# A change to a kernel

A Trainium2 kernel in Tile. Each change is traced through the code before it is run; then its result is given, and at the end why.

## The inputs

The reference program's inputs, by name, type and shape:

~~~text
x: float32 [4, 512, 128]
ctx_1024: float32 [4, 77, 128]
condB_tau: float32 [4]
fside_BxS2_0: float32 [4, 77]
condB_pt: float32 [4]
_lenS2: int32 [4]
L0_xcond_Wq: float32 [128, 128]
L0_xcond_bq: float32 [128]
L0_xcond_Wk: float32 [128, 128]
L0_xcond_bk: float32 [128]
L0_xcond_Wv: float32 [128, 128]
L0_xcond_bv: float32 [128]
L0_xcond_Wo: float32 [128, 128]
L0_xcond_bo: float32 [128]
L0_ffn_ln_gamma: float32 [128]
L0_ffn_ln_beta: float32 [128]
L0_ffn_Wr: float32 [8, 128]
L0_ffn_W12: float32 [8, 1024, 128]
L0_ffn_W3: float32 [8, 128, 512]
L1_xcond_Wq: float32 [128, 128]
L1_xcond_bq: float32 [128]
L1_xcond_Wk: float32 [128, 128]
L1_xcond_bk: float32 [128]
L1_xcond_Wv: float32 [128, 128]
L1_xcond_bv: float32 [128]
L1_xcond_Wo: float32 [128, 128]
L1_xcond_bo: float32 [128]
L1_ffn_w1: float32 [512, 128]
L1_ffn_conv_w: float32 [512, 1, 3]
L1_ffn_conv_b: float32 [512]
L1_ffn_w2: float32 [128, 512]
L2_xcond_W_a: float32 [128, 128]
L2_xcond_W_c: float32 [128, 256]
L2_ffn_Wqkv: float32 [6, 128, 3072]
L2_ffn_q_scale: float32 [6, 64]
L2_ffn_k_scale: float32 [6, 64]
L2_ffn_Wo: float32 [6, 1024, 128]
L2_ffn_ln_g: float32 [6, 128]
L2_ffn_ln_b: float32 [6, 128]
L2_ffn_W1: float32 [6, 128, 682]
L2_ffn_b1: float32 [6, 682]
L2_ffn_W2: float32 [6, 341, 128]
L2_ffn_b2: float32 [6, 128]
L3_xcond_Wq: float32 [128, 128]
L3_xcond_bq: float32 [128]
L3_xcond_Wk: float32 [128, 128]
L3_xcond_bk: float32 [128]
L3_xcond_Wv: float32 [128, 128]
L3_xcond_bv: float32 [128]
L3_xcond_Wo: float32 [128, 128]
L3_xcond_bo: float32 [128]
L3_ffn_Wg: float32 [8, 128]
L3_ffn_W1: float32 [8, 128, 512]
L3_ffn_b1: float32 [8, 512]
L3_ffn_W2: float32 [8, 512, 128]
L3_ffn_b2: float32 [8, 128]
~~~

## The kernel

This version passes the check below. Parts that the changes do not touch are left out, as marked.

~~~python
import math
from contextlib import ExitStack, contextmanager
import numpy as np
import concourse.bass as bass
import concourse.tile as tile
from concourse import mybir
from concourse._compat import with_exitstack
F32 = mybir.dt.float32
BF16 = mybir.dt.bfloat16
I32 = mybir.dt.int32
U32 = mybir.dt.uint32
AF = mybir.ActivationFunctionType
ALU = mybir.AluOpType
AX = mybir.AxisListType
B, S, D, SK = 4, 512, 128, 77
NT = S // 128
NTT = B * NT
H, DK = 16, 8
E, FF = 8, 512
NFC = FF // 128
DEPTH, LH, LD, WIN = 6, 16, 64, 32
INNER = LH * LD
DI = 341
# ... lines 24 to 29 left out
ROW = D + 2
CH_W = [128, 128, DI - 256]
C_ID, C_TRI, C_ONE = 0, 128, 256
# ... lines 33 to 44 left out
R_LG, R_LB, R_B2 = 8, 14, 20
R_E1 = 26
R_B1 = 58
N_ROWS = R_B1 + 36
def constants():
# ... lines 50 to 74 left out
    scale = base.astype(np.float64)[None, :] ** power.astype(np.float64)[:, None]
    scale = np.concatenate([scale, scale], -1)
# ... lines 77 to 103 left out
        self.t, self.taker, self.users, self.left, self.bank = None, None, [], 0, None
    def view(self, *shape, dtype=None):
        t = self.t if dtype is None else self.t.bitcast(dtype)
        v = t[: shape[0], : int(np.prod(shape[1:]))]
        if len(shape) == 3:
            v = v.rearrange("p (a b) -> p a b", b=shape[2])
        elif len(shape) == 4:
            v = v.rearrange("p (a b c) -> p a b c", b=shape[2], c=shape[3])
        return v
class Piece:
    def __init__(self, run, after, takes, uses, cost):
        self.run, self.after, self.takes, self.uses, self.cost = run, after, takes, uses, cost
        self.next, self.path, self.end = [], 0, None
class Plan:
# ... lines 118 to 121 left out
    def bank(self):
        return Slot()
    def buf(self, pool, shape, dtype, name, k=2):
        ring = self.rings.setdefault(name, [])
        ring.append(Slot(lambda: pool.tile(shape, dtype, name=name, bufs=k), ring, k))
        return ring[-1]
    def add(self, run, after=(), takes=(), uses=(), **cost):
        after = [p for p in after if p is not None]
        for s in takes:
            if s.ring is not None:
                i = s.ring.index(s)
                after += [s.ring[i - 1].taker] if i else []
                after += s.ring[i - s.k].users if i >= s.k else []
        for s in uses:
            after.append(s.taker)
        p = Piece(run, list(dict.fromkeys(after)), list(takes), list(uses), cost)
        for s in list(takes) + list(uses):
            s.users.append(p)
            s.left += 1
        for s in takes:
            s.taker = p
        for a in p.after:
            a.next.append(p)
        self.pieces.append(p)
        return p
    def run(self):
        for p in reversed(self.pieces):
            p.path = min(p.cost.values()) + max((n.path for n in p.next), default=0)
        clock = dict.fromkeys(self.engines, 0)
        free = dict.fromkeys(range(8), 0)
        waiting = {p: len(p.after) for p in self.pieces}
        ready = [p for p in self.pieces if not waiting[p]]
        while ready:
            best, reserved = None, 0
            for p in sorted(ready, key=lambda p: -p.path):
                start = max((a.end for a in p.after), default=0)
                n = sum(s.ring is None for s in p.takes)
                if n:
                    if len(free) - reserved < n:
                        reserved = max(reserved, n)
                        continue
                    start = max(start, sorted(free.values())[n - 1])
                    reserved = max(reserved, n)
                e = min(p.cost, key=lambda e: max(start, clock[e]) + p.cost[e])
                start = max(start, clock[e])
                if best is None or start < best[0]:
                    best = start, p, e
            if best is None:
                raise ValueError("no piece can start")
            start, p, e = best
            ready.remove(p)
            for s in p.takes:
                if s.ring is None:
                    s.bank = min(free, key=lambda k: free[k])
                    del free[s.bank]
                    s.t = self.new_bank(s.bank)
                else:
                    s.t = s.make()
            clock[e] = start + p.cost[e]
            p.end = clock[e] + self.LAG[e]
            p.run(self.engines[e])
            for s in p.takes + p.uses:
                s.left -= 1
                if not s.left and s.bank is not None:
                    free[s.bank] = max(q.end for q in s.users)
            for q in p.next:
                waiting[q] -= 1
                if not waiting[q]:
                    ready.append(q)
        if any(p.end is None for p in self.pieces):
            raise ValueError("pieces are left")
@with_exitstack
def tile_kernel(ctx: ExitStack, tc: tile.TileContext, A: dict, out: bass.AP):
    nc = tc.nc
    V, G, SC, PE, DMA = nc.vector, nc.gpsimd, nc.scalar, nc.tensor, nc.sync
    cpool = ctx.enter_context(tc.tile_pool(name="const", bufs=1))
    xpool = ctx.enter_context(tc.tile_pool(name="x", bufs=1))
    small = ctx.enter_context(tc.tile_pool(name="small", bufs=4))
    lnp = ctx.enter_context(tc.tile_pool(name="ln", bufs=2))
# ... lines 201 to 203 left out
    def banks():
        phases[0] += 1
        name = f"ps{phases[0]}"
        with tc.tile_pool(name=name, bufs=1, space=bass.MemoryType.PSUM) as p:
# ... lines 208 to 210 left out
        return homes["one"].tile([128, 512], F32, tag=f"b{k}", bufs=1, name=f"ps_{k}")
# ... lines 212 to 214 left out
        plan = Plan(engines, new_bank)
# ... lines 216 to 229 left out
    def p_tr(*shape):
        return psum(shape, "tr", 2)
# ... lines 232 to 239 left out
    def copy(e, dst, src):
        (e.copy if e is SC else e.tensor_copy)(dst, src)
# ... lines 242 to 245 left out
    ident = cst[:, C_ID : C_ID + 128]
# ... lines 247 to 250 left out
    def three_terms(dst, src, pool, shape, V=V):
# ... lines 252 to 283 left out
    XL = ["L0", "L1", "L3"]
# ... lines 285 to 291 left out
    with banks(), tc.tile_pool(name="prep", bufs=1) as prep:
# ... lines 293 to 321 left out
        t = p_tr(128, 4, D)
        for j in range(4):
            PE.transpose(t[:, j], wraw[:, j], ident)
        evac(wT[:, :4], t)
        t = p_tr(128, 8)
        PE.transpose(t, rows, ident[:8, :8])
        for a, z in ((0, 2), (6, 8)):
            V.tensor_copy(cols[:, a:z], t[:, a:z])
        t = p_tr(128, 2, E)
        for j in range(2):
            PE.transpose(t[:, j], rraw[:, j], ident[:E, :E])
        evac(wr, t)
    def later_weights(plan, pool):
        raw = [plan.buf(pool, [128, 8, D], F32, "raw12") for _ in range(3)]
        rows = plan.buf(pool, [N_ROWS, D], F32, "rows", 1)
        src = [A[f"{n}_xcond_W{m}"] for n in XL[1:] for m in "qkvo"]
        src += [A["L2_xcond_W_a"]] + [A["L2_xcond_W_c"][:, D * k : D * k + D] for k in range(2)]
        for g, r in enumerate(raw):
            bank, n = plan.bank(), min(4, NW - 4 - 4 * g)
            def load(e, g=g, r=r, n=n):
                for j in range(n):
                    e.dma_start(r.t[:, j], src[4 * g + j])
            def flip(e, r=r, n=n, bank=bank):
                for j in range(n):
                    e.transpose(bank.view(128, 4, D)[:, j], r.t[:, j], ident)
            def out(e, g=g, n=n, bank=bank):
                copy(e, wT[:, 4 * g + 4 : 4 * g + 4 + n], bank.view(128, 4, D)[:, :n])
            p = plan.add(load, takes=[r], Q=50 * n)
            p = plan.add(flip, [p], takes=[bank], uses=[r], PE=15 * n)
            plan.add(out, [p], uses=[bank], S=60, V=69)
        bank = plan.bank()
        def blank(e):
            e.memset(rows.t, 0.0)
        def load(e):
            rs = rows.t
            for i in (1, 2):
                vectors(e, rs, i)
            e.dma_start(rs[R_LG : R_LG + DEPTH], A["L2_ffn_ln_g"])
            e.dma_start(rs[R_LB : R_LB + DEPTH], A["L2_ffn_ln_b"])
            e.dma_start(rs[R_B2 : R_B2 + DEPTH], A["L2_ffn_b2"])
            e.dma_start(rs[R_E1 : R_E1 + 32], A["L3_ffn_b1"].rearrange("e (c p) -> (e c) p", p=128))
            for c in range(6):
                off, w = (c // 3) * DI + (c % 3) * 128, CH_W[c % 3]
                e.dma_start(
                    rs[R_B1 + c * DEPTH : R_B1 + (c + 1) * DEPTH, :w], A["L2_ffn_b1"][:, off : off + w]
                )
            e.dma_start(cst[:, C_TRIG:C_TOK], A["cst"][:, C_TRIG:C_TOK])
        def flip(e):
            e.transpose(bank.view(128, N_ROWS), rows.t, ident[:N_ROWS, :N_ROWS])
        def out(e):
            for a, z in ((2, 6), (8, N_ROWS)):
                copy(e, cols[:, a:z], bank.view(128, N_ROWS)[:, a:z])
        p = plan.add(blank, takes=[rows], G=30)
        p = plan.add(load, [p], uses=[rows], Q=500)
        p = plan.add(flip, [p], takes=[bank], uses=[rows], PE=20)
        plan.add(out, [p], uses=[bank], S=45, V=40)
    def col(r):
        return cols[:, r : r + 1]
    tables = ctx.enter_context(tc.tile_pool(name="tables", bufs=1, space=bass.MemoryType.DRAM))
    sent, back = [], []
    for i, cap in enumerate((CAP0, CAP3, CAP3)):
        n = -(-E * cap // 128)
        sent.append(tables.tile([128 * n, ROW], F32, name=f"sent{i}"))
    for i in range(2):
        back.append(tables.tile([2 * NTT * 128, D], F32, name=f"back{i}"))
    def clear(pool, i):
        t = pool.tile([128, NT, D], F32, name="xn")
# ... lines 389 to 400 left out
    def moments(src):
        st = small.tile([128, NT, 6], F32, name="ln_st")
        mv = small.tile([128, NT, 2], F32, name="ln_mv")
        for t in range(NT):
            V.bn_stats(st[:, t], src[:, t])
        for t in range(NT):
            V.bn_aggr(mv[:, t], st[:, t])
        rs = small.tile([128, NT], F32, name="ln_rs")
        G.tensor_scalar(rs, mv[:, :, 1], 1e-5, None, ALU.add)
        G.tensor_tensor(rs, rs, mhalf[:, :NT], ALU.pow)
        return mv, rs
    def layernorm(dst, src, found=None):
        mv, rs = found or moments(src)
        for t in range(NT):
# ... lines 415 to 427 stand in the diff
            if twice:
                e.tensor_scalar(rs.t, mv.t[:, :, 1], 1.0 + 1e-5, 1e-10, ALU.mult, ALU.add)
            else:
# ... lines 431 to 446 stand in the diff
        def transposes(e):
            s = src()
            for t in range(NT):
                e.transpose(bank.view(*shape, dtype=dtype)[:, t], s[:, t], ident if idt is None else idt)
        def out(e):
            (evacuate or copy)(e, dst.t, bank.view(*shape, dtype=dtype))
        p = plan.add(transposes, after, takes=[bank], PE=cost)
        if evacuate:
            return plan.add(out, [p], takes=[dst], uses=[bank], S=79), p
        return plan.add(out, [p], takes=[dst], uses=[bank], S=59, V=69), p
    def to_features(src):
        t = p_tr(128, NT, 128)
        for i in range(NT):
            PE.transpose(t[:, i], src[:, i], ident)
# ... lines 461 to 467 left out
    def open_cross(es):
        pool = es.enter_context(tc.tile_pool(name="cross", bufs=1))
        cross["vpad"] = pool.tile([SK, B, H // 4, 4, 32], F32, name="vpad")
        cross["onep"] = pool.tile([SK, 16, 32], F32, name="onep")
        cross["km"] = pool.tile([128, B, 4, SK], F32, name="km")
        cross["maxes"] = [pool.tile([128, NT, 4, 32], F32, name=f"maxes{j}") for j in range(2)]
        cross["blank"] = False
# ... lines 475 to 488 left out
    def context(plan, pool, i, after=()):
# ... lines 490 to 494 left out
        def keys(e):
            e.matmul(kb.view(128, B, SK), wk, ctxT, start=True, stop=True)
        def biased(e):
            for b in range(B):
                e.tensor_scalar(
                    kT.t[:, b], kb.view(128, B, SK)[:, b], col(R_BK[i]), tau[:, b : b + 1],
                    ALU.add, ALU.mult,
                )
        def values(e):
            r = slice(32 * i, 32 * i + 1)
# ... lines 505 to 508 left out
        p = plan.add(keys, after, takes=[kb], PE=60)
        k = plan.add(biased, [p], takes=[kT], uses=[kb], V=100)
        done = []
        for g in range(4):
            def masked(e, g=g):
                e.tensor_scalar(km[:, :, g], kT.t, cst[:, C_HM + g : C_HM + g + 1], None, ALU.mult)
            done.append(plan.add(masked, [k], uses=[kT], V=48, G=104))
        p = plan.add(values, after, takes=[vb], PE=180)
        for g in range(4):
            def spread(e, g=g):
                t = vb.view(SK, B, D).rearrange("p b (j g d) -> p b j g d", g=4, d=DK)
                copy(e, vpad[:, :, :, g, DK * g : DK * g + DK], t[:, :, :, g])
            done.append(plan.add(spread, [p] + blank[:1], uses=[vb], V=29, S=34))
        return done + blank[1:]
    def cross_attention(plan, wp, i, keys, start):
        wq, wo = wT[:, 4 * i], wT[:, 4 * i + 3]
        vpad, onep, km, maxes = (cross[n] for n in ("vpad", "onep", "km", "maxes"))
        quads = [slice(32 * j, 32 * j + 32) for j in range(4)]
        turned, last = [], []
        for b in range(B):
            xn = plan.buf(wp, [128, NT, D], F32, "xa_n")
            p = norm(plan, b, start[b], xn, "xa")
            xnT = plan.buf(wp, [128, NT, 128], F32, "xa_t")
            p, q = features(plan, lambda xn=xn: xn.t, [p], xnT)
            xn.users.append(q)
            bank, qT = plan.bank(), plan.buf(wp, [128, S], F32, "qT", 3)
            def queries(e, bank=bank, xnT=xnT):
                e.matmul(bank.view(128, S), wq, xnT.t.rearrange("p a b -> p (a b)"), start=True, stop=True)
            def biased(e, bank=bank, qT=qT):
                SC.activation(qT.t, bank.view(128, S), AF.Identity, bias=col(R_BQ[i]))
            p = plan.add(queries, [p], takes=[bank], uses=[xnT], PE=88)
            p = plan.add(biased, [p], takes=[qT], uses=[bank], S=69)
            found = []
            for tt in range(NT):
# ... lines 543 to 555 left out
                for j in range(4):
# ... lines 557 to 560 left out
                    after = [p, turned[b - 2]] if b > 1 else [p]
                    found.append(plan.add(largest, after, uses=[got[j]], V=43))
            def twice(e, b=b):
# ... lines 564 to 586 left out
            for g in range(4):
# ... lines 588 to 595 left out
                es = []
# ... lines 597 to 637 left out
            def out(e, shares=shares, bank=bank):
                copy(e, shares.t, bank.view(128, S))
# ... lines 640 to 668 left out
        at = rp.tile([128, NT], F32, name="t2at")
        V.tensor_reduce(at, c, AX.X, ALU.max)
        return c, at
    class Routing:
# ... lines 673 to 682 left out
            self.before = rp.tile([128, nk, E], F32, name="before", bufs=1)
# ... lines 684 to 694 left out
        def row(self, plan, b, after):
# ... lines 696 to 703 left out
            def scaled(e, dst, src):
                e.activation(dst, src, AF.Identity, scale=col(R_GAM), bias=col(R_BET))
            p, _ = features(
                plan, lambda: rows[:, :, 0, :D], [p], xT, evacuate=None if self.apart else scaled
            )
            gates, pr, m = plan.bank(), buf(full, "p"), buf([128, NT], "pm")
# ... lines 710 to 784 left out
            for k in range(2):
                for tt in range(NT):
# ... lines 787 to 791 left out
                    after = [p, doubled, self.sent] + self.cleared
# ... lines 793 to 798 left out
            def out(e):
                e.tensor_copy(self.all1, bank.view(128, E))
# ... lines 801 to 817 left out
    def experts(plan, wp, tables, results, cap, after, turn_in, hidden, down, arrived, all1=None):
# ... lines 819 to 847 left out
        for e0 in range(E):
# ... lines 849 to 868 left out
            for i in range(0, ni, 4):
                bank, part = plan.bank(), size[i : i + 4]
                n = sum(part)
                def flip(e, i=i, part=part, bank=bank, xe=xe):
                    for j, m in enumerate(part):
                        e.transpose(
                            bank.t[:, 128 * j : 128 * j + m], xe.t[:m, i + j, :D], ident[:m, :m]
                        )
                def out(e, i=i, n=n, bank=bank, xT=xT):
                    (turn_in or copy)(e, xT.t[:, 128 * i : 128 * i + n], bank.t[:, :n])
# ... lines 879 to 886 left out
            done = []
# ... lines 888 to 891 left out
            for i, m in enumerate(size):
                bank = plan.bank()
                def product(e, e0=e0, i=i, m=m, bank=bank, hT=hT):
                    down(e, e0, bank.view(128, D)[:m], hT.t[:, :, 128 * i : 128 * i + m])
# ... lines 896 to 921 left out
    def bit_weights(plan, mp, wp):
        w1, w2 = (wp.tile([128, NFC, 128], F32, name=f"bw{k}", bufs=1) for k in range(2))
# ... lines 924 to 930 left out
        row = plan.buf(wp, [128, FF], F32, "cbrow", 1)
# ... lines 932 to 939 left out
        loaded = plan.add(load, takes=[row], Q=200)
        done = [plan.add(magics, G=30, V=20)]
# ... lines 942 to 967 left out
        for j in range(3):
# ... lines 969 to 972 left out
            def flip(e, bank=bank, wj=wj):
                for c in range(NFC):
                    e.transpose(bank.view(128, NFC, 128)[:, c], wj.t[:, c], ident)
            def out(e, j=j, bank=bank):
                copy(e, w1T[:, j], bank.view(128, FF))
# ... lines 978 to 980 left out
        bank = plan.bank()
# ... lines 982 to 987 left out
        done.append(plan.add(out2, [p], uses=[bank], S=59, V=69))
        return done, w1T, w2T, cb, out_scale, magic
    def bit_ffn(plan, wp, weights, start):
        done, w1T, w2T, cb, out_scale, magic = weights
        last = []
        for b in range(B):
            xn = plan.buf(wp, [128, NT, D], F32, "bx_n")
# ... lines 995 to 1019 left out
            def flip(e, xn=xn, bank=bank):
                for t in range(NT):
                    e.transpose(bank.view(128, NT, 128)[:, t], xn.t[:, t], ident)
            def out(e, xqT=xqT, bank=bank):
                copy(e, xqT.t[:, 1 : S + 1], bank.view(128, S))
# ... lines 1025 to 1028 left out
            for tt in range(NT):
# ... lines 1030 to 1072 left out
                def flip(e, hq=hq, tb=tb):
                    for c in range(NFC):
                        e.transpose(tb.view(128, NFC, 128, dtype=BF16)[:, c], hq.t[:, c], identb)
                def turned(e, hqT=hqT, tb=tb):
                    copy(e, hqT.t, tb.view(128, NFC, 128, dtype=BF16))
                def down(e, hqT=hqT, ob=ob):
                    for c in range(NFC):
                        e.matmul(
                            ob.view(128, D), hqT.t[:, c], w2T[:, c],
                            start=(c == 0), stop=(c == NFC - 1),
                        )
# ... lines 1084 to 1093 left out
    def window_tables(plan, kp, wp):
        pt = kp.tile([128, B], F32, name="pt")
        leni = kp.tile([128, B], I32, name="leni")
        end, st, pe = (kp.tile([128, B], F32, name=n) for n in ("end", "st", "pe"))
# ... lines 1098 to 1102 left out
        bank = plan.bank()
# ... lines 1104 to 1121 left out
        def keys(e):
# ... lines 1123 to 1129 left out
        done = [plan.add(bell, [p], S=46)]
        q = plan.add(keys, takes=[bank], PE=60)
        done.append(plan.add(kept, [p, q], uses=[bank], V=48))
        return done, wk, neg, gauss
    def window_attention(plan, wp, tables, start):
        done, wk, neg, gauss = tables
        full = [128, NT, SK]
        last = []
        for b in range(B):
            xn, xnT = (plan.buf(wp, [128, NT, D], F32, n) for n in ("wa_n", "wa_t"))
# ... lines 1140 to 1184 left out
            def out(e, cb=cb, cT=cT):
                copy(e, cT.t, cb.view(128, NT, 128))
            def final(e, fb=fb, cT=cT, xnT=xnT):
                t = fb.view(128, NT, D)
                for tt in range(NT):
                    e.matmul(t[:, tt], cT.t[:, tt], wT[:, 13], start=True, stop=False)
                    e.matmul(t[:, tt], xnT.t[:, tt], wT[:, 14], start=False, stop=True)
# ... lines 1192 to 1197 left out
            p = plan.add(final, [p], takes=[fb], uses=[cT, xnT], PE=185)
            p = plan.add(tanh, [p], takes=[y], uses=[fb], S=60)
            last.append(plan.add(residual, [p], uses=[y], V=69, G=130))
        return last
    def first_part(kept):
        with ExitStack() as es:
            pool = lambda name, bufs=2: es.enter_context(tc.tile_pool(name=name, bufs=bufs))
# ... lines 1205 to 1208 left out
            with tc.tile_pool(name="xw0", bufs=2) as wp, planned() as plan:
                keys = context(plan, wp, 0)
                done = cross_attention(plan, wp, 0, keys, [[]] * B)
                fill, send, send_back = clear(lnp, 0)
# ... lines 1213 to 1216 left out
                for b in range(B):
                    R.row(plan, b, [done[b]])
                for e0 in range(E):
                    raw, raw3 = (plan.buf(wp, [128, 8, D], F32, "raw12"), plan.buf(wp, [128, FF], F32, "raw3"))
                    def load(e, e0=e0, raw=raw, raw3=raw3):
                        e.dma_start(raw.t, A["L0_ffn_W12"][e0].rearrange("(c p) d -> p c d", p=128))
                        e.dma_start(raw3.t, A["L0_ffn_W3"][e0])
                    loaded = plan.add(load, keys, takes=[raw, raw3], Q=350)
                    for g in range(3):
                        bank = plan.bank()
                        def flip(e, g=g, raw=raw, raw3=raw3, bank=bank):
                            for j in range(4):
                                src = raw.t[:, 4 * g + j] if g < 2 else raw3.t[:, 128 * j : 128 * j + 128]
                                e.transpose(bank.view(128, 4, 128)[:, j], src, ident)
                        def out(e, e0=e0, g=g, bank=bank):
                            dst = w12[:, e0, 4 * g : 4 * g + 4] if g < 2 else w3[:, e0]
                            copy(e, dst, bank.view(128, 4, 128))
                        p = plan.add(flip, [loaded], takes=[bank], uses=[raw if g < 2 else raw3], PE=58)
                        plan.add(out, [p], uses=[bank], S=60, V=69)
            kp = kept()
            with tc.tile_pool(name="m0w", bufs=2) as wp, planned() as plan:
                def turn_in(e, dst, t):
                    e.activation(dst, t, AF.Identity, scale=col(R_GAM), bias=col(R_BET))
                def hidden(plan, e0, c, hT, xT, at, after, first_):
# ... lines 1241 to 1246 left out
                    def times(e):
                        e.tensor_tensor(hT.t[:, c, at], u.view(128, n), hT.t[:, c, at], ALU.mult)
                    p = plan.add(
                        products, after, takes=[g, u] + ([hT] if first_ else []),
# ... lines 1251 to 1253 left out
                    return plan.add(times, [p], uses=[u, hT], V=48)
                def down(e, e0, t, h):
                    for c in range(NFC):
                        e.matmul(t, h[:, c], w3[:, e0, c], start=(c == 0), stop=(c == NFC - 1))
                sends, issued = experts(
                    plan, wp, sent[:1], back[0], CAP0, [], turn_in, hidden, down, R.issued
                )
                weights = bit_weights(plan, kp, wp)
                tables_ = window_tables(plan, kp, wp)
                context(plan, wp, 1, sends[-5].after)
            return issued, weights, tables_
    def middle_part(issued, weights, tables_, Y):
        with ExitStack() as es:
            yp = es.enter_context(tc.tile_pool(name="y0", bufs=2))
            wp = es.enter_context(tc.tile_pool(name="xw1", bufs=2))
            with planned() as plan:
                start = collect(plan, yp, back[0], issued, [])
                last = cross_attention(plan, wp, 1, [], start)
                last = bit_ffn(plan, wp, ([],) + weights[1:], [[p] for p in last])
                last = window_attention(plan, wp, ([],) + tables_[1:], last)
                for b in range(B):
                    xn, bank = plan.buf(wp, [128, NT, D], F32, "y_n", 1), plan.bank()
                    p = norm(plan, b, [last[b]], xn, "yn")
                    def flip(e, xn=xn, bank=bank):
                        for t in range(NT):
                            e.transpose(bank.view(128, NT, 128)[:, t], xn.t[:, t], ident)
                    def low(e, b=b, bank=bank):
                        copy(e, Y[b][0:64, 0:S], bank.view(128, S)[0:64])
                    def high(e, b=b, bank=bank):
                        copy(e, Y[b][64:128, 1 : S + 1], bank.view(128, S)[64:128])
# ... lines 1284 to 1290 stand in the diff
            w1 = yp.tile([128, E, FF], F32, name="w1")
            w2 = yp.tile([128, E, NFC, D], F32, name="w2")
            b2 = yp.tile([128, E, D], BF16, name="b2")
# ... lines 1294 to 1300 stand in the diff
                    row = plan.buf(wp, [128, D], F32, "b2f")
                    def load(e, e0=e0, row=row):
                        e.dma_start(w1[:, e0], A["L3_ffn_W1"][e0])
                        e.dma_start(w2[:, e0], A["L3_ffn_W2"][e0].rearrange("(c p) d -> p c d", p=128))
                        e.dma_start(row.t, A["L3_ffn_b2"][e0].partition_broadcast(128))
                    def terms(e, e0=e0, row=row):
                        three_terms(b2[:, e0], row.t, wp, [128, D], e)
                    p = plan.add(load, keys, takes=[row], Q=250)
                    plan.add(terms, [p], uses=[row], V=120)
                all1 = R.totals(plan)
            with tc.tile_pool(name="m3w", bufs=2) as wp, planned() as plan:
                def hidden(plan, e0, c, hT, xT, at, after, first_):
                    g, n = plan.bank(), at.stop - at.start
                    def product(e):
                        e.matmul(
                            g.view(128, n), w1[:, e0, 128 * c : 128 * c + 128], xT.t[:, at],
                            start=True, stop=True,
                        )
                    def gelu(e):
                        e.activation(
                            hT.t[:, c, at], g.view(128, n), AF.Gelu, bias=col(R_E1 + NFC * e0 + c)
                        )
                    p = plan.add(
                        product, after, takes=[g] + ([hT] if first_ else []),
                        uses=[xT] + ([] if first_ else [hT]), PE=49,
                    )
                    return plan.add(gelu, [p], uses=[g, hT], S=49)
                def down(e, e0, t, h):
                    m = h.shape[-1]
                    e.matmul(t, first[0:32, :m], b2[0:32, e0], start=True, stop=False)
                    for c in range(NFC):
                        e.matmul(t, h[:, c], w2[:, e0, c], start=False, stop=(c == NFC - 1))
                sends, issued = experts(
                    plan, wp, sent[1:], back[1], CAP3, [], None, hidden, down, R.issued,
                    (R.all1, None),
                )
                last = collect(plan, wp, back[1], issued, sends)
                for b in range(B):
# ... lines 1339 to 1345 stand in the diff
            wp = es.enter_context(tc.tile_pool(name="lw", bufs=2))
            qp = es.enter_context(tc.tile_pool(name="lq", bufs=2))
            tp = es.enter_context(tc.tile_pool(name="lt", bufs=2))
            vp = es.enter_context(tc.tile_pool(name="lv", bufs=3))
            swapped = {}
            def pair(tag):
                t = homes["pair"].tile([128, 2, 512], F32, tag=tag, bufs=1, name=f"ps_{tag}")
                return t
            def add_y(b, t, bias=None):
                for r, o in ((slice(0, 64), 0), (slice(64, 128), 1)):
                    dst = Y[b][r, o : o + S]
                    if bias is None:
                        V.tensor_tensor(dst, t[r], dst, ALU.add)
                    else:
                        V.scalar_tensor_tensor(dst, t[r], bias[r], dst, ALU.add, ALU.add)
            class Tile:
                def __init__(self, i, b, tt):
                    self.i, self.b, self.tt = i, b, tt
                    self.rot, self.raw, self.ss = {}, {}, None
            def load(i):
                W = A["L2_ffn_Wqkv"][i]
                w = []
                for j in range(4):
                    t = wp.tile([128, 512], F32, name="wqk", bufs=8)
                    DMA.dma_start(t, W[:, 512 * j : 512 * j + 512])
                    w.append(t)
                wv = wp.tile([128, 2, 512], F32, name="wv")
                for x0 in range(2):
                    DMA.dma_start(
                        wv[:, x0].rearrange("p (k d) -> p k d", d=LD),
                        W[:, 2 * INNER :].rearrange("p (k x d) -> p x k d", x=2, d=LD)[:, x0],
# ... lines 1377 to 1385 stand in the diff
                DMA.dma_start(w2[: CH_W[2], 2], A["L2_ffn_W2"][i][256:DI])
                qs = wp.tile([128, 2, LD], F32, name="qs")
                DMA.dma_start(qs[:, 0], A["L2_ffn_q_scale"][i].partition_broadcast(128))
                DMA.dma_start(qs[:, 1], A["L2_ffn_k_scale"][i].partition_broadcast(128))
                return w, wv, wo, w1, w2, qs
            def tables(qs):
                tabs = wp.tile([128, 4, NT, LD], F32, name="tabs")
                for j in range(4):
                    o = C_TRIG + j * NT * LD
                    src = cst[:, o : o + NT * LD].rearrange("p (t d) -> p t d", d=LD)
                    if j % 2 == 0:
                        G.tensor_tensor(
                            tabs[:, j], src, bc(qs[:, j // 2], [128, NT, LD], 1), ALU.mult
                        )
                    else:
                        for x0 in range(2):
                            a, z = slice(32 * x0, 32 * x0 + 32), slice(32 - 32 * x0, 64 - 32 * x0)
                            G.tensor_tensor(
                                tabs[:, j, :, a], src[:, :, a],
# ... lines 1405 to 1407 left out
            def queries_or_keys(T, kind, c):
# ... lines 1409 to 1411 left out
                lhs = Y[b][:, 128 * tt : 128 * tt + 128]
                t = p_mm(128, 8, LD)
                PE.matmul(t, lhs, T.w[2 * kind + c], start=True, stop=True)
                sq = tp.tile([128, 8, LD], F32, name="sq")
                SC.activation(sq, t, AF.Square)
                T.raw[kind, c] = t, sq
            def rotate(T, kind, c):
                tt = T.tt
                t, sq = T.raw.pop((kind, c))
                a = tp.tile([128, 8, LD], F32, name="rc", bufs=6)
                V.tensor_tensor(a, t, bc(T.tabs[:, 2 * kind, tt], [128, 8, LD], 1), ALU.mult)
                r = tp.tile([128, 8, LD], F32, name="rs")
# ... lines 1424 to 1435 left out
            def normalise(T):
# ... lines 1437 to 1441 left out
                SC.activation(y, ss, AF.Ln, scale=-2.0)
                SC.activation(y, y, AF.Exp, scale=-0.5)
# ... lines 1444 to 1450 left out
            def turned(T, kind):
# ... lines 1452 to 1457 left out
                for c in range(2):
                    SC.copy(
# ... lines 1460 to 1466 left out
            def values(T, x0):
# ... lines 1468 to 1475 left out
                t = p_tr(128, 8, LD)
                src = Y[b] if x0 == 0 else swapped[b]
                PE.matmul(t, src[:, 128 * tt : 128 * tt + 128], T.wv[:, x0], start=True, stop=True)
# ... lines 1479 to 1489 left out
            def scores(T):
                T.banks = pair("sc").rearrange("p z (k d) -> p z k d", d=64)
                for w in range(4):
                    for z in range(2):
                        r = slice(64 * (z ^ (w // 2)), 64 * (z ^ (w // 2)) + 64)
# ... lines 1495 to 1499 left out
                for k in range(LH // 2):
                    for w in range(4):
                        for z in range(2):
                            r = slice(64 * (z ^ (w // 2)), 64 * (z ^ (w // 2)) + 64)
# ... lines 1504 to 1508 left out
            def softmax(T):
                P = tp.tile([128, LH // 2, 2, LD], F32, name="P", bufs=1)
# ... lines 1511 to 1517 left out
                SC.activation(T.P, T.P, AF.Exp, scale=8.0)
            def probabilities(T):
                T.PT = tp.tile([128, LH // 2, 128], F32, name="PT", bufs=1)
                for g in range(2):
                    SC.copy(T.PT[:, 4 * g : 4 * g + 4], to_features(T.P[:, 4 * g : 4 * g + 4]))
            def average(T, g):
                if g == 0:
                    T.attn = tp.tile([128, LH // 2, 2, LD], F32, name="attn", bufs=1)
                T.means = pair("av")[:, :, : 4 * LD + 4].rearrange("p x (k d) -> p x k d", d=LD + 1)
                for k in range(4):
                    for w in range(4):
                        for x0 in range(2):
                            r = slice(64 * (x0 ^ (w // 2)), 64 * (x0 ^ (w // 2)) + 64)
# ... lines 1531 to 1543 left out
            def attended(T):
                flat = T.attn.rearrange("p k x d -> p k (x d)")
                T.aT = tp.tile([128, LH // 2, 128], F32, name="aT", bufs=1)
                for g in range(2):
                    SC.copy(T.aT[:, 4 * g : 4 * g + 4], to_features(flat[:, 4 * g : 4 * g + 4]))
# ... lines 1549 to 1553 left out
            def residual(T):
                t = T.out
                for r, o in ((slice(0, 64), 0), (slice(64, 128), 1)):
                    dst = Y[T.b][r, 128 * T.tt + o : 128 * T.tt + o + 128]
                    V.tensor_tensor(dst, t[r], dst, ALU.add)
            def ff_moments(F):
                F.t = pair("sc")[:, 0].rearrange("p (a b) -> p a b", b=128)
                for tt in range(NT):
                    PE.transpose(F.t[:, tt], Y[F.b][:, 128 * tt : 128 * tt + 128], ident)
                F.xn = lnp.tile([128, NT, D], F32, name="xn")
                SC.copy(F.xn, F.t)
                F.found = moments(F.xn)
            def ff_norm(F):
                layernorm(F.xn, F.xn, F.found)
            def ff_turn(F):
                t = pair("sc")[:, 0]
                for tt in range(NT):
                    PE.transpose(t[:, 128 * tt : 128 * tt + 128], F.xn[:, tt], ident)
                F.xnT = lnp.tile([128, S], F32, name="xnT")
# ... lines 1573 to 1579 stand in the diff
                    n, o = CH_W[c], DI + 128 * c
                    PE.matmul(t[:n, j], F.w1[:, o : o + n], F.xnT, start=True, stop=True)
                for j, c in enumerate(chunks):
                    n = CH_W[c]
                    SC.activation(
                        F.h[:n, c], t[:n, j], AF.Gelu, bias=col(R_B1 + (3 + c) * DEPTH + F.i)[:n]
                    )
            def ff_up(F, *chunks):
                t = pair("sc")
                for j, c in enumerate(chunks):
                    n, o = CH_W[c], 128 * c
                    PE.matmul(t[:n, j], F.w1[:, o : o + n], F.xnT, start=True, stop=True)
                for j, c in enumerate(chunks):
                    n = CH_W[c]
                    V.scalar_tensor_tensor(
                        F.h[:n, c], t[:n, j], col(R_B1 + c * DEPTH + F.i)[:n], F.h[:n, c],
                        ALU.add, ALU.mult,
                    )
            def ff_down(F):
                t = pair("sc")[:, 0]
                for c in range(3):
                    n = CH_W[c]
                    PE.matmul(t, F.w2[:n, c], F.h[:n, c], start=(c == 0), stop=(c == 2))
                add_y(F.b, t, col(R_B2 + F.i))
            def swap(b):
                t = tp.tile([128, S], F32, name="yw")
                SC.copy(
                    t.rearrange("p (t x d) -> p t x d", t=NT, x=2)[:, :, ::-1],
                    Y[b][:, 0:S].rearrange("p (t x d) -> p t x d", t=NT, x=2),
                )
                swapped[b] = t
            def ff_stage(F, phase, second):
                F.w1, F.w2 = loaded[F.i][3:5]
                if phase == 0 and not second:
                    ff_moments(F)
                elif phase == 1:
                    ff_gate(F, 0, 1) if second else ff_turn(F)
                elif phase == 2 and second:
                    ff_up(F, 0, 1)
                elif phase == 2:
                    ff_gate(F, 2)
                    SC.preload_act_table_set(EXP_LN)
                elif phase == 3:
                    ff_down(F) if second else ff_up(F, 2)
            tiles = [Tile(i, b, tt) for i in range(DEPTH) for b in range(B) for tt in range(NT)]
            rows = [Tile(i, b, 0) for i in range(DEPTH) for b in range(B)]
            loaded = {0: load(0)}
# ... lines 1627 to 1633 stand in the diff
                m, phase = divmod(n - 6, 4)
                F = rows[m] if 0 <= m < len(rows) else None
                if T:
                    if n % 16 == 7 and T.i + 1 < DEPTH:
                        loaded[T.i + 1] = load(T.i + 1)
                    if n == 4:
                        fill, send, send_back = clear(lnp, 1)
                        fill(G)
                        send(DMA)
                        send_back(DMA)
                    if n % 16 == 15 and T.i + 1 < DEPTH:
                        tabs[T.i + 1] = tables(loaded[T.i + 1][5])
                    T.before = tiles[n - 1] if T.tt else None
                    T.w, T.wv, T.wo = loaded[T.i][:3]
# ... lines 1648 to 1654 left out
                if F:
                    ff_stage(F, phase, False)
# ... lines 1657 to 1678 left out
                if T and T.tt == NT - 1 and n + 1 < len(tiles):
                    swap(tiles[n + 1].b)
                if T1:
                    scores(T1)
                if T:
                    rotate(T, 1, 1)
                if T:
                    normalise(T)
                if T1:
                    softmax(T1)
                if T2:
                    project_out(T2)
                    residual(T2)
                if F and phase == 0:
                    ff_norm(F)
                if T:
                    values(T, 0)
# ... lines 1696 to 1710 stand in the diff
            G.memset(y[64:128, 0:1], 0.0)
            Y.append(y)
        with ExitStack() as es:
# ... lines 1714 to 1723 stand in the diff
    nc = bacc.Bacc("TRN2", target_bir_lowering=False, num_devices=1)
    arrays, A = {}, {}
    for name, a in {**inputs, "cst": constants()}.items():
        a = np.ascontiguousarray(a)
        key = f"in_{name.strip('_')}_dram"
        arrays[key] = a
        A[name] = nc.dram_tensor(key, a.shape, mybir.dt.from_np(a.dtype), kind="ExternalInput").ap()
    out = nc.dram_tensor("out_0_dram", (B, S, D), F32, kind="ExternalOutput").ap()
    with tile.TileContext(nc) as tc:
        tile_kernel(tc, A, out)
    r = run_bass_kernel_spmd(nc, [arrays], core_ids=[0])
    return r.results[0]["out_0_dram"]
~~~

## The check

Each version is built for the chip and then run in the instruction-level simulator with its race detector on. The run must end, and the outputs must be finite and agree with the reference within bounds. A version can fail by a data race, a semaphore race, a deadlock, NaN or inf, wrong values, a read of memory that it has not written, or a refusal by the build. The simulator fills memory that was never written with NaN and refuses most reads of bytes that still belong to an earlier tile. Tile gives a tile its slot at its first write; tiles of one tag take their slots in the order in which the code first writes them, while other ready work may be reordered; a deadlock over slots is found when the kernel is built. The race detector takes semaphore waits and drains, with what follows from them, as order. Queue order serves between TensorE's matmuls and transposes, except in the row-tile case below; on another engine it does not order a compute instruction's write after an earlier compute instruction's read, whatever the distance. It also counts as data races, when nothing orders them, two engines on one PSUM bank and 32-partition quadrant, reads included; two matmuls from different row tiles of one tiling mode into one bank and quadrant; and two Pool instructions in which different Q7 cores both read or both write the same 16 partitions, the cores being counted from each operand's start partition. A wait on an engine's compute instruction covers its earlier compute instructions. Most reads of SBUF or PSUM bytes last written under another tensor's name are refused, padding included.

## Change 1, to the kernel above

~~~diff
--- before.py
+++ after.py
@@ -415,13 +415,14 @@
             V.tensor_scalar(
                 dst[:, t], src[:, t], mv[:, t, 0:1], rs[:, t : t + 1], ALU.subtract, ALU.mult
             )
-    def norm(plan, b, after, dst, name, twice=False):
+    def norm(plan, b, after, dst, name, twice=False, src=None):
         st = plan.buf(small, [128, NT, 6], F32, f"{name}_st")
         mv = plan.buf(small, [128, NT, 2], F32, f"{name}_mv")
         rs = plan.buf(small, [128, NT], F32, f"{name}_rs")
         def find(e):
+            v = src.t if src else x[b]
             for t in range(NT):
-                e.bn_stats(st.t[:, t], x[b][:, t])
+                e.bn_stats(st.t[:, t], v[:, t])
             for t in range(NT):
                 e.bn_aggr(mv.t[:, t], st.t[:, t])
         def inverse(e):
@@ -431,16 +432,17 @@
                 e.tensor_scalar(rs.t, mv.t[:, :, 1], 1e-5, None, ALU.add)
             e.tensor_tensor(rs.t, rs.t, mhalf[:, :NT], ALU.pow)
         def apply(e):
-            d = dst.t if isinstance(dst, Slot) else dst
+            d, v = dst.t if isinstance(dst, Slot) else dst, src.t if src else x[b]
             for t in range(NT):
                 e.tensor_scalar(
-                    d[:, t], x[b][:, t], mv.t[:, t, 0:1], rs.t[:, t : t + 1],
+                    d[:, t], v[:, t], mv.t[:, t, 0:1], rs.t[:, t : t + 1],
                     ALU.subtract, ALU.mult,
                 )
-        p = plan.add(find, after, takes=[st, mv], V=124)
+        seen = [src] if src else []
+        p = plan.add(find, after, takes=[st, mv], uses=seen, V=124)
         p = plan.add(inverse, [p], takes=[rs], uses=[mv], G=135)
         takes = [dst] if isinstance(dst, Slot) else []
-        return plan.add(apply, [p], takes=takes, uses=[mv, rs], V=112, G=175)
+        return plan.add(apply, [p], takes=takes, uses=[mv, rs] + seen, V=112, G=175)
     def features(plan, src, after, dst, cost=54, idt=None, dtype=None, rows=128, evacuate=None, width=128):
         bank = plan.bank()
         shape = [rows, NT, width]
@@ -1284,7 +1286,7 @@
                     p = plan.add(flip, [p], takes=[bank], uses=[xn], PE=54)
                     plan.add(low, [p], uses=[bank], S=59, V=69)
                     plan.add(high, [p], uses=[bank], S=59, V=69)
-    def last_part():
+    def last_part(lf, Y, weights):
         with ExitStack() as es:
             pool = lambda name, bufs=2: es.enter_context(tc.tile_pool(name=name, bufs=bufs))
             yp, mp = pool("y3", 1), pool("m3")
@@ -1294,7 +1296,10 @@
             R = Routing(mp, wr[:, 1], CAP3, True)
             with tc.tile_pool(name="xw3", bufs=2) as wp, planned() as plan:
                 keys = context(plan, wp, 2)
-                done = cross_attention(plan, wp, 2, keys, [[]] * B)
+                start = [[add_local(plan, Y, b, [])] for b in range(B - 1)]
+                p = last_feed_forward(plan, lf, Y, weights)
+                start.append([add_local(plan, Y, B - 1, [p])])
+                done = cross_attention(plan, wp, 2, keys, start)
                 for b in range(B):
                     R.row(plan, b, [done[b]])
                 for e0 in range(E):
@@ -1339,7 +1344,7 @@
                     def store(e, b=b):
                         e.dma_start(out[b].rearrange("(t p) d -> p t d", p=128), x[b])
                     plan.add(store, last[b], Q=40)
-    def local_transformer(Y):
+    def local_transformer(Y, lf):
         with ExitStack() as es:
             es.enter_context(banks())
             es.enter_context(tc.manual_schedule())
@@ -1377,9 +1382,9 @@
                     )
                 wo = wp.tile([128, 8, D], F32, name="wo")
                 DMA.dma_start(wo, A["L2_ffn_Wo"][i].rearrange("(c p) d -> p c d", p=128))
-                w1 = wp.tile([128, 2 * DI], F32, name="lw1")
+                w1 = lf.tile([128, 2 * DI], F32, name="lw1")
                 DMA.dma_start(w1, A["L2_ffn_W1"][i])
-                w2 = wp.tile([128, 3, D], F32, name="lw2")
+                w2 = lf.tile([128, 3, D], F32, name="lw2")
                 DMA.dma_start(
                     w2[:, 0:2], A["L2_ffn_W2"][i][0:256].rearrange("(c p) d -> p c d", p=128)
                 )
@@ -1573,7 +1578,7 @@
                 SC.activation(
                     F.xnT, t, AF.Identity, scale=col(R_LG + F.i), bias=col(R_LB + F.i)
                 )
-                F.h = tp.tile([128, 3, S], F32, name="fh", bufs=1)
+                F.h = lf.tile([128, 3, S], F32, name="fh", bufs=1)
             def ff_gate(F, *chunks):
                 t = pair("sc")
                 for j, c in enumerate(chunks):
@@ -1627,7 +1632,7 @@
             tabs = {0: tables(loaded[0][5])}
             swap(0)
             SC.preload_act_table_set(EXP_LN)
-            for n in range(len(tiles) + 10):
+            for n in range(len(tiles) + 2):
                 T = tiles[n] if n < len(tiles) else None
                 T1 = tiles[n - 1] if 0 <= n - 1 < len(tiles) else None
                 T2 = tiles[n - 2] if 0 <= n - 2 < len(tiles) else None
@@ -1696,15 +1701,83 @@
                     values(T, 1)
                 if F:
                     ff_stage(F, phase, True)
-            for b in range(B):
-                for r, o in ((slice(0, 64), 0), (slice(64, 128), 1)):
-                    t = p_tr(128, NT, 64)
-                    for tt in range(NT):
-                        PE.transpose(
-                            t[:, tt], Y[b][r, 128 * tt + o : 128 * tt + o + 128], ident[r, r]
-                        )
-                    V.tensor_tensor(x[b][:, :, r], x[b][:, :, r], t, ALU.add)
-    with tc.tile_pool(name="y", bufs=1) as yp:
+            return loaded[DEPTH - 1][3:5]
+    def last_feed_forward(plan, lf, Y, weights):
+        w1, w2 = weights
+        i, b, chunks = DEPTH - 1, B - 1, range(3)
+        bank, raw = plan.bank(), plan.buf(lnp, [128, NT, D], F32, "xn")
+        def flip(e):
+            for t in range(NT):
+                e.transpose(bank.view(128, NT, 128)[:, t], Y[b][:, 128 * t : 128 * t + 128], ident)
+        def out(e):
+            copy(e, raw.t, bank.view(128, NT, 128))
+        p = plan.add(flip, takes=[bank], PE=54)
+        p = plan.add(out, [p], takes=[raw], uses=[bank], S=59, V=69)
+        xn = plan.buf(lnp, [128, NT, D], F32, "xn")
+        p = norm(plan, b, [p], xn, "yn", src=raw)
+        xnT = plan.buf(lnp, [128, NT, 128], F32, "xnT")
+        def scaled(e, dst, src):
+            e.activation(dst, src, AF.Identity, scale=col(R_LG + i), bias=col(R_LB + i))
+        p, q = features(plan, lambda: xn.t, [p], xnT, evacuate=scaled)
+        xn.users.append(q)
+        h = plan.buf(lf, [128, 3, S], F32, "fh", 1)
+        gates, ups, sum_ = ([plan.bank() for _ in c] for c in (chunks, chunks, [0]))
+        def product(o, banks_):
+            def run(e):
+                for c in chunks:
+                    n, a = CH_W[c], o + 128 * c
+                    e.matmul(
+                        banks_[c].view(n, S), w1[:, a : a + n], xnT.t.rearrange("p a b -> p (a b)"),
+                        start=True, stop=True,
+                    )
+            return run
+        def gelu(e):
+            for c in chunks:
+                n = CH_W[c]
+                e.activation(
+                    h.t[:n, c], gates[c].view(n, S), AF.Gelu,
+                    bias=col(R_B1 + (3 + c) * DEPTH + i)[:n],
+                )
+        def times(e):
+            for c in chunks:
+                n = CH_W[c]
+                e.scalar_tensor_tensor(
+                    h.t[:n, c], ups[c].view(n, S), col(R_B1 + c * DEPTH + i)[:n], h.t[:n, c],
+                    ALU.add, ALU.mult,
+                )
+        def down(e):
+            for c in chunks:
+                n = CH_W[c]
+                e.matmul(
+                    sum_[0].view(128, S), w2[:n, c], h.t[:n, c], start=(c == 0), stop=(c == 2)
+                )
+        def add(e):
+            for r, o in ((slice(0, 64), 0), (slice(64, 128), 1)):
+                dst = Y[b][r, o : o + S]
+                e.scalar_tensor_tensor(
+                    dst, sum_[0].view(128, S)[r], col(R_B2 + i)[r], dst, ALU.add, ALU.add
+                )
+        g = plan.add(product(DI, gates), [p], takes=gates, uses=[xnT], PE=284)
+        u = plan.add(product(0, ups), [p], takes=ups, uses=[xnT], PE=284)
+        p = plan.add(gelu, [g], takes=[h], uses=gates, S=330)
+        p = plan.add(times, [p, u], uses=ups + [h], V=215)
+        p = plan.add(down, [p], takes=sum_, uses=[h], PE=284)
+        return plan.add(add, [p], uses=sum_, V=152)
+    def add_local(plan, Y, b, after):
+        bank = plan.bank()
+        def flip(e):
+            t = bank.view(128, 2, NT, 64)
+            for r, o in ((slice(0, 64), 0), (slice(64, 128), 1)):
+                for tt in range(NT):
+                    a = 128 * tt + o
+                    e.transpose(t[:, o, tt], Y[b][r, a : a + 128], ident[r, r])
+        def add(e):
+            v = x[b].rearrange("p t (r d) -> p r t d", r=2)
+            e.tensor_tensor(v, v, bank.view(128, 2, NT, 64), ALU.add)
+        p = plan.add(flip, after, takes=[bank], PE=60)
+        return plan.add(add, [p], uses=[bank], V=80)
+    with ExitStack() as stay:
+        yp = stay.enter_context(tc.tile_pool(name="y", bufs=1))
         Y = []
         for b in range(B):
             y = yp.tile([128, S + 1], F32, name=f"y{b}", tag=f"y{b}")
@@ -1714,10 +1787,11 @@
             open_cross(es)
             kept = lambda: es.enter_context(tc.tile_pool(name="b1", bufs=1, side="right"))
             middle_part(*first_part(kept), Y)
-        local_transformer(Y)
-    with ExitStack() as es:
-        open_cross(es)
-        last_part()
+        lf = stay.enter_context(tc.tile_pool(name="lf", bufs=2, side="right"))
+        weights = local_transformer(Y, lf)
+        with ExitStack() as es:
+            open_cross(es)
+            last_part(lf, Y, weights)
 def kernel(**inputs):
     import concourse.bacc as bacc
     from concourse.bass_utils import run_bass_kernel_spmd
~~~

### Trace

1. The hunks in order.
- `norm` gains `src`; `find` and `apply` read `src.t` and list it under `uses`.
- `last_part` takes `lf, Y, weights`, and `cross_attention` starts from the `add_local` pieces.
- `local_transformer` takes `lf`; `lw1`, `lw2` and `fh` move to pool `lf`.
- The loop bound goes from `len(tiles) + 10` to `len(tiles) + 2`.
- The closing transposes and adds are removed; `loaded[5][3:5]` is returned.
- New `last_feed_forward`: tags `xn`, `xnT` in `lnp`, `yn_*` in `small`, `fh` in `lf`, nine PSUM banks over its life.
- New `add_local`: one bank per batch row, viewed `[128, 2, NT, 64]`.
- Pools `y` and `lf` stay open through `last_part`.

2. Loop bound. There are 6·4·4 = 96 tiles and 24 rows. `divmod(n - 6, 4)` gives row m at n = 6+4m … 9+4m. Row 0 runs at 6..9, row 11 at 50..53, row 22 at 94..97, row 23 at 98..101. The new loop ends at n = 97, where T2 = tiles[95] gets `project_out` and `residual`, and row 22 gets `ff_down`. Only row 23 (i=5, b=3) is dropped, and `last_feed_forward` sets `i, b = DEPTH - 1, B - 1`. Lines 1657 to 1678 are left out; a stage lagging more than two tiles cannot be checked. The printed stages are complete.

3. Values of `last_feed_forward`. The transposes read `Y[b][:, 128*t : 128*t+128]` as `ff_moments` does. `norm` with `src=raw` adds 1e-5 and raises to `mhalf`, like `moments`. Gates use offset `DI` and bias `R_B1 + (3+c)*DEPTH + i`; ups use offset 0 and bias `R_B1 + c*DEPTH + i`. For c=2 the gate columns are 341+256 = 597 .. 682 = 2·DI, inside `w1`. `add` repeats `add_y` with `R_B2 + i`. `gelu` writes `h.t[:n, c]` before `times` and `down` read the same `[:n, c]`. The arithmetic matches the dropped row.

4. Rings and tags. `raw` and `xn` are ring entries 0 and 1 of "xn", k=2, so both are live during `apply`; `xn` is taken after `raw.taker`. Does the tag change its slot count? `lnp` has `bufs=2` and `plan.buf` passes 2; `fh` is 1 in both places; `yn_*` used k=2 in `middle_part` too. `xnT` is `[128, NT, 128]` fp32, 2048 bytes, the size of the earlier `[128, S]`. Each earlier `xn` tile has all its readers in code before this plan, so slots come free. No slot cycle appears.

5. Weights. `lw1` and `lw2` rotate over two slots of `lf`; load 5 is issued at n = 71, and no later load follows, so its tiles keep their bytes and names until `lf` closes. `load(i+1)` at n = 16i+7 needs the slot of layer i−1, whose last row 4i−1 ends at n = 16i+5. Reads in `product` and `down` are of written data.

6. Planner banks. `gates` and `ups` take three banks each. Every bank taker's users become ready without another bank: `gelu` and `times` take none, and `down` takes one after `times` has freed six. At worst g and u hold six banks and `gelu` then frees three. "No piece can start" is not reached by these pieces. The pieces run in one Tile program, which draws the RAW order on `Y[3]` from `add` to `add_local`'s `flip`, also passed as `[p]`.

7. Engines. `times` and both `add` pieces are VectorE only, each with one PSUM tensor input. In `last_feed_forward.add` the operands `[r]` all start at the same partition. `apply` may go to GpSimd, and reads only SBUF there. In `add_local.add`, `v` is `p r t d` with steps 64, 128, 1, against bank index `[o, tt, d]`: feature half r of token tile tt, as the removed code added. All operands are legal.

8. `add_local.flip`. The bank view is `[128, 2, 4, 64]` fp32 = 512 values, one whole bank. The eight transposes:
- o=0: input `Y[b][0:64, 128*tt : …]`, `ident[0:64, 0:64]`, output columns 0..255, all 128 partitions.
- o=1: input `Y[b][64:128, 128*tt+1 : …]`, `ident[64:128, 64:128]`, output columns 256..511, all 128 partitions.
Both have K=64 and 128 output partitions, so one tiling mode. The Trainium skill, "TensorE: Matmul & The Clock Gate", states that a transpose is a matmul and that the row tile position follows the start partition of its SBUF operands. So o=0 is row tile 0 and o=1 is row tile 64, and both write all four quadrants of one bank.

9. Does anything order the fourth transpose (o=0, tt=3) before the fifth (o=1, tt=0)? They are issued back to back on TensorE inside one `flip`. They write disjoint columns of one tile, and no other engine's instruction lies between them: the only reader, `add`, follows all eight. Tile gives two TensorE instructions queue order only, and the check does not accept queue order across row tiles. The Trainium skill, "PSUM — Partial Sum Buffer", states that different row tiles may not access one bank at once, and that such writes into one bank and quadrant raise the collision error even so. The removed code called `t = p_tr(128, NT, 64)` inside the loop over `r`, so each half had its own tile of tag "tr", and a reuse of a slot waited on the VectorE add. That separation is gone. Could a wait on the fifth transpose help? Its inputs `Y[b][64:128]` and `ident` come from other engines, and such a wait says nothing of the fourth transpose's completion. The conflict stands for b = 0, 1, 2 and 3.

10. Is the passing `scores` a counter-example? It uses `pair("sc")` with index z selecting a bank, and `r` depends on `z ^ (w // 2)`; the matmul lines are left out, so it settles nothing here.

11. Space. `y` now stays: 4·513·4 = 8208 bytes, padded slightly. `lf` holds 2·2728 + 2·1536 + 6144 = 14672 bytes. About 22.4 KiB more is live in `last_part`, beside `w1` and `w2` at 16 KiB each. The sizes of `Routing`, the `cross_attention` buffers and `experts` are left out, so the total cannot be formed. In `local_transformer` the three tags only change pool. `lf` opens after `b1` has closed on the right side. A refusal for space is possible but not shown.

12. Weighing. A space refusal would be met first, at build, but no printed line establishes it. The same-bank writes from row tiles 0 and 64 in `add_local.flip` follow from printed lines and occur on every schedule, at the first `add_local` piece to run. Values, slots and initialisation close. The forecast is a data race, a PSUM bank conflict between row tiles.

Verdict before the run: it fails with a data race (chance of passing: 10 in 100).

### Result

The version failed with a data race.

~~~text
PsumBankConflict: PSUM bank conflict (core 0): PE WRITE(ps_0_34195) and the earlier PE WRITE(ps_0_34195) both use PSUM bank 0, partitions 0-31, and nothing orders them: the earlier instruction is PE instruction #21279 and engine PE is only synchronized with PE instructions through #21275. PSUM collision: two Tensor Engine matmuls from different row tiles (stationary operands at SBUF partitions 0 and 64, tiling mode 64x128) write the same PSUM bank quadrant (partitions 0-127 and 0-127) without ordering. The PE array runs different row tiles of one tiling mode concurrently; on trn2 this is NRT error 1004 (PSUM_COLLISION) at 4 or more fp32 columns per matmul and silently wrong sums at 1-2 columns.
Prior Instruction I-34199 :  PE Matmult out=[dt.float32@ps_0_34195_set+192:[[512, 128], [1, 64]]] in=[dt.float32@cst_67_set:[[1914, 64], [1, 64]], dt.float32@y0_189_set+384:[[513, 64], [1, 128]]] start_tensor_calc=True stop_tensor_calc=True is_transpose=True tile_size=(64, 128) tile_position=(0, 0) 
Current Instruction I-34200 :  PE Matmult out=[dt.float32@ps_0_34195_set+256:[[512, 128], [1, 64]]] in=[dt.float32@cst_67_set+122560:[[1914, 64], [1, 64]], dt.float32@y0_189_set+32833:[[513, 64], [1, 128]]] start_tensor_calc=True stop_tensor_calc=True is_transpose=True tile_size=(64, 128) tile_position=(64, 0) 
~~~

## Trying a fix

Steps 8 and 9 found it: the prior matmul at `ps_0_34195_set+192` is o=0, tt=3 in row tile 0, and the current one at `+256` is o=1, tt=0 in row tile 64. `add_local` needs one bank for each half, as the removed loop had.

~~~diff
--- before.py
+++ after.py
@@ -1765,16 +1765,18 @@
         return plan.add(add, [p], uses=sum_, V=152)
     def add_local(plan, Y, b, after):
-        bank = plan.bank()
+        halves = [plan.bank() for _ in range(2)]
         def flip(e):
-            t = bank.view(128, 2, NT, 64)
             for r, o in ((slice(0, 64), 0), (slice(64, 128), 1)):
                 for tt in range(NT):
                     a = 128 * tt + o
-                    e.transpose(t[:, o, tt], Y[b][r, a : a + 128], ident[r, r])
+                    e.transpose(
+                        halves[o].view(128, NT, 64)[:, tt], Y[b][r, a : a + 128], ident[r, r]
+                    )
         def add(e):
-            v = x[b].rearrange("p t (r d) -> p r t d", r=2)
-            e.tensor_tensor(v, v, bank.view(128, 2, NT, 64), ALU.add)
-        p = plan.add(flip, after, takes=[bank], PE=60)
-        return plan.add(add, [p], uses=[bank], V=80)
+            for r, o in ((slice(0, 64), 0), (slice(64, 128), 1)):
+                v = x[b][:, :, r]
+                e.tensor_tensor(v, v, halves[o].view(128, NT, 64), ALU.add)
+        p = plan.add(flip, after, takes=halves, PE=60)
+        return plan.add(add, [p], uses=halves, V=80)
     with ExitStack() as stay:
         yp = stay.enter_context(tc.tile_pool(name="y", bufs=1))
~~~

Each bank now receives transposes from one row tile only, and a later taker of the bank waits for the VectorE add that read it. The piece takes two of eight banks and its add takes none, so the planner can always free them. No SBUF is added, and the failing version already passed the build. A later fault in `last_feed_forward` or the left-out lines may still show, since the run stopped at batch row 0. Chance of passing: 85 in 100.

The patched version passed the check.

The run confirms the cause and shows no later fault in the simulator; the patched version was not run on a chip. The patch cures the fault: the two row tiles write different banks and stay free to overlap, with no wait added between them. It gives up one more PSUM bank and the single VectorE add for both halves. The printed code of change 1 shows no other place to mend.

## Why change 1 failed

The deciding rule stands in the message and in the Trainium skill, "PSUM — Partial Sum Buffer": matmuls from different row tiles of one tiling mode must not write one bank and quadrant unordered, disjoint columns or not. Queue order does not cover that case.

What protected the earlier lines was a separate tile of tag "tr" for each half, since live tiles do not share a bank. With 64 fp32 columns per transpose, the message and that page give error 1004 on trn2; no chip run was made.

The trace in hindsight. Steps 8 and 9 decided it, and step 9 named the exact pair reported. Step 6 is false in two details, though its conclusion held. `gelu` frees the three `gates` banks and `times` frees only the three `ups` banks, not six. Also `times`, the user of `ups`, is not ready until `product(DI, gates)` has taken three further banks. The space doubt of step 11 is settled, since the version was built and ran. The patched version differs from the failing one only in `add_local`, and its pass settles the values, tags and weights of steps 2 to 5 for the simulator. Steps 2, 10 and 11 rested on left-out lines and said so. The trace named no second fault.

To carry over. When a change packs several transposes or matmuls into one PSUM bank, check the start partition of each one's SBUF operands: two whose operands lie in different row tiles of one tiling mode, as here at partitions 0 and 64, must not write one bank and quadrant unless a wait or an explicit drain orders them. A separate bank for each row tile avoids the conflict without a wait.
